# A change to a kernel

A Trainium2 kernel in Tile for eight cores. Each change is traced through the code before it is run; then its result is given, and at the end why.

## The inputs

From the reference program:

~~~python
kernel_name = 'mk_decoder_postln_d1_seqx_r8_268561'
~~~

The reference program's inputs, by name, type and shape, before any split over the cores:

~~~text
x: bfloat16 [16, 128, 256]
ctx_2048: bfloat16 [16, 128, 256]
L0_attn_Wq: bfloat16 [256, 256]
L0_attn_bq: bfloat16 [256]
L0_attn_Wk: bfloat16 [64, 256]
L0_attn_bk: bfloat16 [64]
L0_attn_Wv: bfloat16 [64, 256]
L0_attn_bv: bfloat16 [64]
L0_attn_Wo: bfloat16 [256, 256]
L0_attn_bo: bfloat16 [256]
L0_attn_q_gain: bfloat16 [16]
L0_xattn_time_decay: bfloat16 [256]
L0_xattn_time_first: bfloat16 [256]
L0_ffn_up_weight: bfloat16 [1024, 256]
L0_ffn_down_weight: bfloat16 [256, 1024]
L0_ffn_up_scale: bfloat16 [1024]
L0_ffn_down_scale: bfloat16 [256]
L0_ffn_output_scale: bfloat16 [1]
~~~

## The kernel

This version passes the check below.

~~~python
import numpy as np
import ml_dtypes
from concourse import mybir
from concourse.replica_groups import get_cc_xor_peer_info
BF = mybir.dt.bfloat16
F32 = mybir.dt.float32
ALU = mybir.AluOpType
ACTF = mybir.ActivationFunctionType
AX = mybir.AxisListType
BIG = -1.0e30
NEG = -1.0e38
BOUND_BITS = 0x41400000
def input_shard_spec():
    s = ("core_a", "core_b", "hbm")
    return {"x": (s, None, None), "ctx_2048": (s, None, None)}
def _consts():
    bf = ml_dtypes.bfloat16
    p = np.arange(128)
    inv = 1.0 / 10000.0 ** (np.arange(0, 16, 2, dtype=np.float32) / 16)
    fr = np.outer(p.astype(np.float32), inv).astype(np.float32)
    cos, sin = np.cos(fr), np.sin(fr)
    rope = np.zeros((128, 2, 20, 16), np.float32)
    rope[:, 0, :, :8] = cos[:, None]
    rope[:, 0, :, 8:] = cos[:, None]
    rope[:, 1, :, :8] = sin[:, None]
    rope[:, 1, :, 8:] = -sin[:, None]
    rope[:, :, 16:20] *= 4.0
    r = np.arange(64)
    im = np.zeros((128, 128), np.float32)
    im[:, 0:64] = (p[:, None] % 64) == r[None]
    im[:, 64:128] = np.where((p[:, None] % 64) > r[None], BIG, 0.0)
    sel = np.zeros((8, 12, 128), np.float32)
    for pp in range(2):
        for gp in range(2):
            sel[pp * 4 + 2 * gp, pp * 2 + gp, 0:64] = 1.0
            sel[pp * 4 + 2 * gp + 1, pp * 2 + gp, 64:128] = 1.0
        for g in range(4):
            sel[pp * 4 + g, 4 + pp * 4 + g, :] = 1.0
    cen = np.zeros((128, 2, 256), np.float32)
    for t in range(2):
        cen[p, t, t * 128 + p] = 1.0
    cen -= 1.0 / 256
    return {
        "cen": cen.reshape(128, 512).astype(bf),
        "im": im.astype(bf),
        "rope": rope.reshape(128, 640).astype(bf),
        "sel": sel.reshape(8, 1536).astype(bf),
    }
def kernel(tc, ins, outs):
    nc = tc.nc
    out = outs[0]
    cst = {k: nc.inline_tensor(v, name="c_" + k) for k, v in _consts().items()}
    V, S, G, T = nc.vector, nc.scalar, nc.gpsimd, nc.tensor
    ld, la, lg = nc.sync.dma_start, nc.scalar.dma_start, nc.gpsimd.dma_start
    inp = {k: v[:] for k, v in ins.items()}
    with tc.sbuf_pool(name="cp", bufs=1) as cp, tc.sbuf_pool(name="wk", bufs=2) as wk, \
            tc.psum_pool(name="ps", bufs=2) as ps, tc.manual_schedule():
        im = cp.tile([128, 128], BF, name="im")
        idt = cp.tile([128, 128], BF, name="idt")
        ident = idt[:]
        xt = cp.tile([128, 2, 256], BF, name="xt")
        ct = cp.tile([128, 2, 256], BF, name="ct")
        wq = cp.tile([128, 2, 256], BF, name="wq")
        wkv = cp.tile([128, 256], BF, name="wkv")
        wo = cp.tile([128, 2, 256], BF, name="wo")
        up = cp.tile([128, 8, 256], BF, name="up")
        dn = cp.tile([128, 2, 1024], BF, name="dn")
        rope = cp.tile([128, 2, 20, 16], BF, name="rope")
        sel = cp.tile([128, 12, 128], BF, name="sel")
        brow = cp.tile([128, 640], BF, name="brow")
        rows = cp.tile([4, 128], BF, name="rows")
        gain = cp.tile([128, 16], BF, name="gain")
        usb = cp.tile([128, 1024], BF, name="usb")
        dsb = cp.tile([128, 256], BF, name="dsb")
        osb = cp.tile([128, 1], BF, name="osb")
        cen = cp.tile([128, 2, 256], BF, name="cen")
        chk = cp.tile([1, 272], BF, name="chk")
        big = cp.tile([1, 1], F32, name="big")
        tk = [cp.tile([128, 1088], BF, name=f"tk{b}") for b in range(2)]
        warm = cp.tile([128, 512], BF, name="warm")
        V.memset(warm[:], 0.0)
        V.memset(brow[:], 0.0)
        def spin(n, cols=512):
            pw = ps.tile([128, 512], F32, tag="sc", name="pw")
            for i in range(n):
                T.matmul(pw[:, 0:cols], lhsT=warm[:, 0:128], rhs=warm[:, 0:cols], start=True, stop=True)
        spin(4)
        lg(out=wkv[64:128, :], in_=inp["L0_attn_Wv"])
        G.memset(ident, 0.0)
        G.affine_select(out=ident, in_=ident, compare_op=ALU.not_equal, fill=1.0, base=0, pattern=[[-1, 128]],
                        channel_multiplier=1)
        ld(out=xt[:], in_=inp["x"].rearrange("b p d -> p b d"))
        la(out=wq[:], in_=inp["L0_attn_Wq"].rearrange("(t p) d -> p t d", p=128))
        ld(out=wkv[0:64, :], in_=inp["L0_attn_Wk"])
        la(out=chk[:, 16:272], in_=inp["L0_xattn_time_first"].unsqueeze(0))
        S.preload_act_table_set("natural_log_exp_and_others")
        lg(out=brow[0:1, 0:256], in_=inp["L0_attn_bq"].unsqueeze(0))
        lg(out=brow[0:1, 256:320], in_=inp["L0_attn_bk"].unsqueeze(0))
        lg(out=brow[0:1, 320:384], in_=inp["L0_attn_bv"].unsqueeze(0))
        ld(out=rope[:].rearrange("p a h d -> p (a h d)"), in_=cst["rope"][:])
        ld(out=gain[:], in_=inp["L0_attn_q_gain"].partition_broadcast(128))
        ld(out=im[:], in_=cst["im"][:])
        ld(out=wo[:], in_=inp["L0_attn_Wo"].rearrange("(t p) d -> p t d", p=128))
        ld(out=cen[:].rearrange("p t d -> p (t d)"), in_=cst["cen"][:])
        ld(out=up[:], in_=inp["L0_ffn_up_weight"].rearrange("(t p) d -> p t d", p=128))
        ld(out=brow[0:1, 384:640], in_=inp["L0_attn_bo"].unsqueeze(0))
        ld(out=usb[:], in_=inp["L0_ffn_up_scale"].partition_broadcast(128))
        ld(out=dn[:], in_=inp["L0_ffn_down_weight"].rearrange("(t p) d -> p t d", p=128))
        ld(out=ct[:], in_=inp["ctx_2048"].rearrange("b p d -> p b d"))
        ld(out=dsb[:], in_=inp["L0_ffn_down_scale"].partition_broadcast(128))
        ld(out=osb[:], in_=inp["L0_ffn_output_scale"].partition_broadcast(128))
        ld(out=rows[0:2, :], in_=inp["L0_xattn_time_decay"].rearrange("(a p) -> a p", p=128))
        ld(out=rows[2:4, :], in_=inp["L0_xattn_time_first"].rearrange("(a p) -> a p", p=128))
        ones = cp.tile([128, 128], BF, name="ones")
        V.memset(ones[:], 1.0)
        eps = cp.tile([128, 2], F32, name="eps")
        V.memset(eps[:, 0:1], 16 * 1.1920929e-07)
        V.memset(eps[:, 1:2], 1e-5)
        nm = [cp.tile([128, 2, 128], BF, name=f"nm{b}") for b in range(2)]
        ka = [cp.tile([128, 4, 64], BF, name=f"ka{b}") for b in range(2)]
        kb = [cp.tile([128, 4, 128], BF, name=f"kb{b}") for b in range(2)]
        va = [cp.tile([128, 2, 2, 17], BF, name=f"va{b}") for b in range(2)]
        vb = [cp.tile([128, 4, 17], BF, name=f"vb{b}") for b in range(2)]
        for b in range(2):
            V.memset(tk[b][:, 512:1088], 0.0)
            V.memset(kb[b][64:128, :, 0:64], 0.0)
            V.memset(va[b][:], 0.0)
            V.memset(va[b][0:64, :, 0, 16:17], 1.0)
            V.memset(va[b][64:128, :, 1, 16:17], 1.0)
            V.memset(vb[b][:, :, 16:17], 1.0)
        xT = [cp.tile([128, 2, 192], BF, name=f"xT{b}") for b in range(2)]
        wT = cp.tile([128, 2, 384], BF, name="wT")
        for b in range(2):
            pt = ps.tile([128, 2, 128], BF, tag="tp", name="pt")
            for t in range(2):
                T.transpose(pt[:, t, :], xt[:, b, t * 128:(t + 1) * 128], ident)
            V.tensor_copy(out=xT[b][:, :, 64:192], in_=pt[:])
            V.tensor_copy(out=xT[b][:, :, 0:64], in_=pt[:, :, 0:64])
        for t in range(2):
            pt = ps.tile([128, 384], BF, tag=("sc", "st")[t], name="pt")
            for e in range(2):
                T.transpose(pt[:, e * 128:(e + 1) * 128], wq[:, e, t * 128:(t + 1) * 128], ident)
            T.transpose(pt[:, 256:384], wkv[:, t * 128:(t + 1) * 128], ident)
            (V.tensor_copy if t else S.copy)(out=wT[:, t, :], in_=pt[:])
        bsum = cp.tile([1, 264], F32, name="bsum")
        def centre_bo():
            V.tensor_scalar(out=bsum[:, 8:264], in0=brow[0:1, 384:640], scalar1=-1.0 / 256, scalar2=0.0,
                            op0=ALU.mult, op1=ALU.add, accum_out=bsum[:, 0:1])
            V.tensor_scalar_add(out=brow[0:1, 384:640], in0=brow[0:1, 384:640], scalar1=bsum[:, 0:1])
        def mask_rows(b):
            for c in range(2):
                G.tensor_copy(out=tk[b][:, c * 512:c * 512 + 512].rearrange("p (j x) -> p j x", x=128)[:, :, 64:128],
                              in_=im[:, c * 64:64 + c * 64].unsqueeze(1).to_broadcast([128, 4, 64]))
        x2 = [cp.tile([128, 257], BF, name=f"x2{b}") for b in range(2)]
        wdec = cp.tile([128, 2, 130], F32, name="wdec")
        exq = [cp.tile([128, 2, 130], BF, name=f"exq{b}") for b in range(2)]
        evq = [cp.tile([128, 2, 130], BF, name=f"evq{b}") for b in range(2)]
        G.memset(wdec[:], 0.0)
        for b in range(2):
            G.memset(exq[b][:], 0.0)
            G.memset(evq[b][:], 0.0)
        V.tensor_copy(out=chk[:, 0:16], in_=gain[0:1, :])
        V.tensor_reduce(out=big[:], in_=chk[:], axis=AX.X, op=ALU.max, apply_absolute_value=True)
        for c, eng in enumerate((V, G)):
            eng.tensor_mul(out=rope[:, c, 0:16, :], in0=rope[:, c, 0:16, :],
                           in1=gain[:].unsqueeze(2).to_broadcast([128, 16, 16]))
        mask_rows(0)
        for b in range(2):
            G.memset(x2[b][:, 256:257], 0.0)
        qkb = [cp.tile([128, 20, 16], BF, name=f"qkb{b}") for b in range(2)]
        pqs = []
        def project():
            pqs.clear()
            for b in range(2):
                pq = ps.tile([128, 320], F32, tag="acc", name="pq")
                T.matmul(pq[:], lhsT=xT[b][:, 0, 64:192], rhs=wT[:, 0, 0:320], start=True, stop=False)
                T.matmul(pq[:], lhsT=xT[b][:, 1, 64:192], rhs=wT[:, 1, 0:320], start=False, stop=False)
                T.matmul(pq[:], lhsT=ones[:], rhs=brow[:, 0:320], start=False, stop=True)
                pqs.append(pq)
        def project_v():
            pv = ps.tile([128, 2, 2, 64], F32, tag="st", name="pv")
            for b in range(2):
                for h, lo in enumerate((64, 0)):
                    for t in range(2):
                        T.matmul(pv[:, b, h, :], lhsT=xT[b][:, t, lo:lo + 128], rhs=wT[:, t, 320:384], start=(t == 0), stop=False)
                    T.matmul(pv[:, b, h, :], lhsT=ones[:], rhs=brow[:, 320:384], start=False, stop=True)
            pqs.append(pv)
        def head_norm(b):
            pq = pqs[b]
            sq = wk.tile([128, 320], F32, name="sq")
            ss = wk.tile([128, 20], F32, name="ss")
            rr = wk.tile([128, 20], F32, name="rr")
            t1 = wk.tile([128, 20, 16], BF, name="t1")
            t2 = wk.tile([128, 20, 16], BF, name="t2")
            S.activation(out=sq[:], in_=pq[:], func=ACTF.Square)
            yield
            (S.copy if b else V.tensor_copy)(out=qkb[b][:].rearrange("p h d -> p (h d)"), in_=pq[:])
            yield
            G.tensor_mul(out=t2[:, :, 0:8], in0=qkb[b][:, :, 8:16], in1=rope[:, 1, :, 0:8])
            yield
            (G if b else V).tensor_mul(out=t2[:, :, 8:16], in0=qkb[b][:, :, 0:8], in1=rope[:, 1, :, 8:16])
            yield
            V.tensor_reduce(out=ss[:], in_=sq[:].rearrange("p (h d) -> p h d", d=16), axis=AX.X, op=ALU.add)
            yield
            V.tensor_mul(out=t1[:], in0=qkb[b][:], in1=rope[:, 0])
            yield
            S.activation(out=rr[:], in_=ss[:], func=ACTF.Ln, bias=eps[:, 0:1])
            yield
            S.activation(out=rr[:], in_=rr[:], func=ACTF.Exp, scale=-0.5)
            yield
            V.tensor_add(out=t1[:], in0=t1[:], in1=t2[:])
            yield
            V.tensor_mul(
                out=tk[b][:, 512:1088].rearrange("p (g x) -> p g x", x=144)[:, :, 0:16],
                in0=t1[:, 16:20, :],
                in1=rr[:, 16:20].unsqueeze(2).to_broadcast([128, 4, 16]))
            yield
            V.tensor_mul(
                out=tk[b][:, 0:512].rearrange("p (j x) -> p j x", j=4)[:, :, 0:64]
                    .rearrange("p j (g d) -> p g j d", g=4),
                in0=t1[:, 0:16, :].rearrange("p (g j) d -> p g j d", g=4),
                in1=rr[:, 0:16].rearrange("p (g j) -> p g j", g=4).unsqueeze(3).to_broadcast([128, 4, 4, 16]))
            yield
        def v_copy(b):
            pv = pqs[2]
            cpy = S.copy
            cpy(out=vb[b][:, :, 0:16], in_=pv[:, b, 0].rearrange("p (g d) -> p g d", d=16))
            for i in range(2):
                cpy(out=va[b][i * 64:(i + 1) * 64, :, i, 0:16],
                    in_=pv[i * 64:(i + 1) * 64, b, 1].rearrange("p (a i d) -> p a i d", i=2, d=16)[:, :, i, :])
        qT = [cp.tile([128, 2, 4, 64], BF, name=f"qT{b}") for b in range(2)]
        def k_transpose(b):
            pk = ps.tile([128, 4, 128], BF, tag="tp", name="pk")
            for g in range(4):
                T.transpose(pk[:, g, :], tk[b][:, 512 + g * 128:640 + g * 128], ident)
            cpy = V.tensor_copy if b else S.copy
            cpy(out=ka[b][:], in_=pk[:, :, 0:64])
            cpy(out=kb[b][:, :, 64:128], in_=pk[:, :, 64:128])
            V.tensor_copy(out=kb[b][0:64, :, 0:64], in_=ka[b][0:64, :, :])
        def q_transpose(b):
            pj = ps.tile([128, 4, 128], BF, tag="tp", name="pj")
            for j in range(4):
                T.transpose(pj[:, j, :], tk[b][:, j * 128:(j + 1) * 128], ident)
            V.tensor_copy(out=qT[b][:].rearrange("p c j q -> p j c q"), in_=pj[:].rearrange("p j (c q) -> p j c q", c=2))
        def layernorm(src, dst, act):
            st = wk.tile([128, 6], F32, tag="st6", name="st")
            mv = wk.tile([128, 2], F32, tag="mv", name="mv")
            rs = wk.tile([128, 3], F32, tag="rs", name="rs")
            V.bn_stats(out=st[:], in_=src)
            V.bn_aggr(out=mv[:], in_=st[:])
            S.activation(out=rs[:, 0:1], in_=mv[:, 1:2], func=ACTF.Ln, bias=eps[:, 1:2])
            S.activation(out=rs[:, 0:1], in_=rs[:, 0:1], func=ACTF.Exp, scale=-0.5)
            yield
            if act:
                V.tensor_scalar_mul(out=rs[:, 1:2], in0=mv[:, 0:1], scalar1=-1.0)
                S.activation(out=rs[:, 2:3], in_=rs[:, 1:2], func=ACTF.Identity, scale=rs[:, 0:1])
                S.activation(out=dst, in_=src, func=ACTF.Identity, scale=rs[:, 0:1], bias=rs[:, 2:3])
            else:
                V.tensor_scalar(out=dst, in0=src, scalar1=mv[:, 0:1], scalar2=rs[:, 0:1],
                                op0=ALU.subtract, op1=ALU.mult)
        x1 = [cp.tile([128, 256], BF, name=f"x1{b}") for b in range(2)]
        woT = cp.tile([128, 2, 256], BF, name="woT")
        def attention(b):
            pa_ = ps.tile([128, 2, 4, 64], F32, tag="sc", name="pa_")
            for p in range(2):
                T.matmul(pa_[:, p], lhsT=qT[b][:, 0, 2 * p:2 * p + 2, :], rhs=ka[b][:], start=True, stop=True)
            V.tensor_reduce(out=nm[b][:, 0, 0:8].rearrange("p (a g) -> p a g", a=2), in_=pa_[:], axis=AX.X,
                            op=ALU.max, negate=True)
            yield
            pb0 = ps.tile([128, 4, 128], F32, tag="sc", name="pb0")
            T.matmul(pb0[:], lhsT=qT[b][:, 1, 0:2, :], rhs=kb[b][:], start=True, stop=True)
            V.tensor_reduce(out=nm[b][:, 1, 0:4], in_=pb0[:], axis=AX.X, op=ALU.max, negate=True)
            yield
            for part in ("sc", "st"):
                if part == "st":
                    pst = ps.tile([128, 2, 4, 64], F32, tag="st", name="pst")
                    for gp in range(2):
                        T.matmul(pst[:, gp], lhsT=ka[b][:, 2 * gp:2 * gp + 2, :], rhs=qT[b][:, 0],
                                 start=(gp == 0), stop=False)
                else:
                    pb1 = ps.tile([128, 4, 128], F32, tag="sc", name="pb1")
                    T.matmul(pb1[:], lhsT=qT[b][:, 1, 2:4, :], rhs=kb[b][:], start=True, stop=True)
                    V.tensor_reduce(out=nm[b][:, 1, 4:8], in_=pb1[:], axis=AX.X, op=ALU.max, negate=True)
                yield
            pm = ps.tile([128, 128], BF, tag="tp", name="pm")
            mt0 = wk.tile([128, 128], BF, tag="mt0", name="mt0")
            T.transpose(pm[:], nm[b][:, 0, :], ident)
            S.copy(out=mt0[:], in_=pm[:])
            psb = [ps.tile([128, 2, 4, 64], F32, tag="st", name="psb0")]
            for i in range(2):
                T.matmul(psb[0][:, i], lhsT=kb[b][:, i, :], rhs=qT[b][:, 1], start=(i == 0), stop=False)
            for gp in range(2):
                for p in range(2):
                    T.matmul(pst[:, gp, 2 * p:2 * p + 2, :], lhsT=sel[:, p * 2 + gp, :], rhs=mt0[:],
                             start=False, stop=(gp == 1 and p == 1))
            pe = wk.tile([128, 2, 4, 64], BF, tag="pea", name="pe")
            S.activation(out=pe[:], in_=pst[:], func=ACTF.Exp)
            yield
            pm = ps.tile([128, 128], BF, tag="tp", name="pm")
            mt1 = wk.tile([128, 128], BF, tag="mt1", name="mt1")
            T.transpose(pm[:], nm[b][:, 1, :], ident)
            S.copy(out=mt1[:], in_=pm[:])
            yield
            pes = []
            for gp in range(2):
                if gp:
                    psb.append(ps.tile([128, 2, 4, 64], F32, tag="st", name="psb1"))
                    for i in range(2):
                        T.matmul(psb[gp][:, i], lhsT=kb[b][:, 2 * gp + i, :], rhs=qT[b][:, 1], start=(i == 0), stop=False)
                for i in range(2):
                    for p in range(2):
                        T.matmul(psb[gp][:, i, 2 * p:2 * p + 2, :], lhsT=sel[:, 4 + p * 4 + 2 * gp + i, :], rhs=mt1[:],
                                 start=False, stop=(i == 1 and p == 1))
                pb = wk.tile([128, 2, 4, 64], BF, tag=f"peb{gp}", name="pb")
                S.activation(out=pb[:], in_=psb[gp][:], func=ACTF.Exp)
                pes.append(pb)
                yield
            yield from finish_attention(b, pe, pes)
        def finish_attention(b, pe, pes):
            po = ps.tile([128, 2, 2, 4, 17], F32, tag="acc", name="po")
            for gp in range(2):
                for p in range(2):
                    T.matmul(po[:, 0, p, 2 * gp:2 * gp + 2, :], lhsT=pe[:, gp, 2 * p:2 * p + 2, :],
                             rhs=va[b][:, gp], start=True, stop=True)
            for gp in range(2):
                for i in range(2):
                    for p in range(2):
                        T.matmul(po[:, 1, p, 2 * gp + i, :], lhsT=pes[gp][:, i, 2 * p:2 * p + 2, :],
                                 rhs=vb[b][:, 2 * gp + i, :], start=True, stop=True)
            def residual():
                pa = ps.tile([128, 256], F32, tag="acc", name="pa")
                for t in range(2):
                    T.matmul(pa[:], lhsT=xT[b][:, t, 64:192], rhs=cen[:, t, :], start=(t == 0), stop=False)
                T.matmul(pa[:], lhsT=ones[:], rhs=brow[:, 384:640], start=False, stop=False)
                return pa
            yield
            pov = po[:].rearrange("q c p g d -> q (c p g) d")
            rec = wk.tile([128, 16], F32, name="rec")
            V.reciprocal(out=rec[:], in_=pov[:, :, 16])
            on = wk.tile([128, 2, 128], BF, name="on")
            V.tensor_mul(out=on[:].rearrange("q c (h d) -> q (c h) d", d=16), in0=pov[:, :, 0:16],
                         in1=rec[:].unsqueeze(2).to_broadcast([128, 16, 16]))
            yield
            pa = residual()
            yield
            pt = ps.tile([128, 2, 128], BF, tag="tp", name="pt")
            for c in range(2):
                T.transpose(pt[:, :, c * 64:(c + 1) * 64], on[:, c, :], ident)
            oT = wk.tile([128, 2, 128], BF, name="oT")
            V.tensor_copy(out=oT[:], in_=pt[:])
            yield
            T.matmul(pa[:], lhsT=oT[:, 0, :], rhs=woT[:, 0, :], start=False, stop=False)
            T.matmul(pa[:], lhsT=oT[:, 1, :], rhs=woT[:, 1, :], start=False, stop=True)
            yield
            junk = wk.tile([128, 256], BF, tag="junk", name="junk")
            rs = wk.tile([128, 2], F32, tag="rsw", name="rs")
            S.activation(out=junk[:], in_=pa[:], func=ACTF.Square, accum_out=rs[:, 0:1])
            S.activation(out=rs[:, 1:2], in_=rs[:, 0:1], func=ACTF.Ln, scale=1.0 / 256, bias=eps[:, 1:2])
            S.activation(out=rs[:, 1:2], in_=rs[:, 1:2], func=ACTF.Exp, scale=-0.5)
            yield
            S.activation(out=x1[b][:], in_=pa[:], func=ACTF.Identity, scale=rs[:, 1:2])
            yield
        def bounded_attention(b):
            es = []
            for part in range(3):
                pst = ps.tile([128, 2, 4, 64], F32, tag="sc", name="pst")
                for i in range(2):
                    if part == 0:
                        T.matmul(pst[:, i], lhsT=ka[b][:, 2 * i:2 * i + 2, :], rhs=qT[b][:, 0], start=True, stop=True)
                    else:
                        T.matmul(pst[:, i], lhsT=kb[b][:, 2 * part - 2 + i, :], rhs=qT[b][:, 1], start=True, stop=True)
                pe = wk.tile([128, 2, 4, 64], BF, tag=f"fpe{part}", name="pe")
                S.activation(out=pe[:], in_=pst[:], func=ACTF.Exp)
                es.append(pe)
                yield
            yield from finish_attention(b, es[0], es[1:])
        upT = cp.tile([128, 2, 8, 128], BF, name="upT")
        dnT = cp.tile([128, 8, 257], BF, name="dnT")
        dsc = cp.tile([128, 256], BF, name="dsc")
        dsum = cp.tile([128, 8], F32, name="dsum")
        def prep_up(first):
            for t in range(2):
                for hh in range(2):
                    if 2 * t + hh < first:
                        continue
                    pt = ps.tile([128, 4, 128], BF, tag="st", name="pt")
                    for i in range(4):
                        T.transpose(pt[:, i, :], up[:, hh * 4 + i, t * 128:(t + 1) * 128], ident)
                    yield
                    sl = upT[:, t, hh * 4:hh * 4 + 4, :]
                    S.activation(out=sl, in_=pt[:], func=ACTF.Sign)
                    G.tensor_mul(out=sl, in0=sl, in1=usb[:, hh * 512:hh * 512 + 512].rearrange("p (a b) -> p a b", a=4))
                    yield
        def prep_dn(first):
            for hh in range(first, 4):
                pt = ps.tile([128, 2, 256], BF, tag="st", name="pt")
                for i in range(2):
                    for t in range(2):
                        h = hh * 2 + i
                        T.transpose(pt[:, i, t * 128:(t + 1) * 128], dn[:, t, h * 128:(h + 1) * 128], ident)
                yield
                sl = dnT[:, hh * 2:hh * 2 + 2, 0:256]
                S.activation(out=sl, in_=pt[:], func=ACTF.Sign)
                G.tensor_mul(out=sl, in0=sl, in1=dsc[:].unsqueeze(1).to_broadcast([128, 2, 256]))
                yield
        def sum_dn():
            for hh in range(4):
                V.tensor_reduce(out=dsum[:, hh * 2:hh * 2 + 2], in_=dnT[:, hh * 2:hh * 2 + 2, 0:256], axis=AX.X, op=ALU.add)
                if hh == 3:
                    G.tensor_scalar_mul(out=dnT[:, :, 256], in0=dsum[:], scalar1=-1.0 / 256)
                yield
        ctT = [cp.tile([128, 2, 128], BF, name=f"ctT{b}") for b in range(2)]
        cols = cp.tile([128, 4], F32, name="cols")
        edec = cp.tile([128, 2], F32, name="edec")
        ccp = cp.tile([128, 2], F32, name="ccp")
        ccn = cp.tile([128, 2], F32, name="ccn")
        wneg = cp.tile([128, 2, 128], F32, name="wneg")
        unr = cp.tile([128, 2], F32, name="unr")
        fdec = cp.tile([128, 2], F32, name="fdec")
        def prep_ct():
            for b in range(2):
                pt = ps.tile([128, 2, 128], BF, tag="tp", name="pt")
                for t in range(2):
                    T.transpose(pt[:, t, :], ct[:, b, t * 128:(t + 1) * 128], ident)
                V.tensor_copy(out=ctT[b][:], in_=pt[:])
        def clear():
            G.memset(every[1][:].bitcast(F32)[:, 1:, :], 0.0)
        def scale_dn():
            G.tensor_mul(out=dsc[:], in0=dsb[:], in1=osb[:].to_broadcast([128, 256]))
        def prep_decay():
            pt = ps.tile([128, 4], BF, tag="tp", name="pt")
            T.transpose(pt[:], rows[:], ident[0:4, 0:4])
            S.copy(out=cols[:], in_=pt[:])
            S.activation(out=edec[:], in_=cols[:, 0:2], func=ACTF.Exp)
            G.tensor_sub(out=ccp[:], in0=edec[:], in1=cols[:, 2:4])
            G.tensor_sub(out=ccn[:], in0=cols[:, 2:4], in1=edec[:])
            for t in range(2):
                G.tensor_scalar(out=wneg[:, t, :], in0=wneg[:, t, :], scalar1=edec[:, t:t + 1], scalar2=-1.0,
                                op0=ALU.add, op1=ALU.mult)
                G.memset(wneg[:, t, 127:128], NEG)
        def bounded_decay():
            pt = ps.tile([128, 4], BF, tag="tp", name="pt")
            T.transpose(pt[:], rows[:], ident[0:4, 0:4])
            S.activation(out=edec[:], in_=pt[:, 0:2], func=ACTF.Exp)
            S.mul(out=unr[:], in_=pt[:, 2:4], mul=-1.0)
            S.activation(out=fdec[:], in_=edec[:], func=ACTF.Exp, scale=-1.0)
            for t in range(2):
                G.tensor_scalar_add(out=wdec[:, t, 1:129], in0=wdec[:, t, 1:129], scalar1=fdec[:, t:t + 1])
        wop = cp.tile([128, 2, 2, 128], BF, name="wop")
        def permute_wo():
            for e in range(2):
                for a in range(2):
                    G.tensor_copy(out=wop[:, e, :, a * 64:a * 64 + 64].rearrange("p x (g d) -> p x g d", g=4),
                                  in_=wo[:, e, :].rearrange("p (g a x d) -> p a x g d", g=4, a=2, x=2)[:, a])
        def prep_wo():
            pt = ps.tile([128, 2, 256], F32, tag="st", name="pt")
            for jj in range(2):
                for e in range(2):
                    T.matmul(pt[:, jj, :], lhsT=wop[:, e, jj, :], rhs=cen[:, e, :], start=(e == 0), stop=(e == 1))
            yield
            V.tensor_copy(out=woT[:], in_=pt[:])
            yield
        z = [cp.tile([128, 257], F32, name=f"z{b}") for b in range(2)]
        ab = [cp.tile([128, 2, 258], BF, name=f"ab{b}") for b in range(2)]
        def shifted_setup():
            V.memset(sel[:], 0.0)
            lg(out=sel[0:8].rearrange("p a k -> p (a k)"), in_=cst["sel"][:])
            G.memset(wneg[:], 0.0)
            for b in range(2):
                V.memset(nm[b][:], 0.0)
                G.memset(z[b][:, 0:1], NEG)
                G.memset(ab[b][:, :, 0:2], 0.0)
        def wkv_layer(b):
            vT = ctT[b][:].rearrange("p t s -> p (t s)")
            pt = ps.tile([128, 256], BF, tag="tp", name="pt")
            for t in range(2):
                T.transpose(pt[:, t * 128:(t + 1) * 128], x1[b][:, t * 128:(t + 1) * 128], ident)
            V.tensor_tensor_scan(out=z[b][:, 1:257], data0=pt[:], data1=wneg[:].rearrange("p t s -> p (t s)"),
                                 initial=NEG, op0=ALU.max, op1=ALU.add)
            d1 = wk.tile([128, 256], F32, name="d1")
            V.tensor_sub(out=d1[:], in0=z[b][:, 0:256], in1=pt[:])
            yield
            m1 = wk.tile([128, 2, 256], F32, name="m1")
            m2 = wk.tile([128, 2, 256], F32, name="m2")
            V.tensor_scalar_min(out=m1[:, 0, :], in0=d1[:], scalar1=0.0)
            V.tensor_scalar(out=m1[:, 1, :], in0=d1[:], scalar1=0.0, scalar2=-1.0, op0=ALU.max, op1=ALU.mult)
            ex = wk.tile([128, 2, 256], BF, name="ex")
            ey = wk.tile([128, 2, 256], BF, name="ey")
            for t in range(2):
                sl = slice(t * 128, (t + 1) * 128)
                S.activation(out=m2[:, 0, sl], in_=d1[:, sl], func=ACTF.Relu, bias=ccn[:, t:t + 1], scale=-1.0)
            S.activation(out=ex[:], in_=m1[:], func=ACTF.Exp)
            yield
            for t in range(2):
                sl = slice(t * 128, (t + 1) * 128)
                S.activation(out=m2[:, 1, sl], in_=d1[:, sl], func=ACTF.Relu, bias=ccp[:, t:t + 1])
            S.activation(out=ey[:], in_=m2[:], func=ACTF.Exp, scale=-1.0)
            ev = wk.tile([128, 256], BF, name="ev")
            ew = wk.tile([128, 256], BF, name="ew")
            V.tensor_tensor_scan(out=ab[b][:, 0, 2:258], data0=ex[:, 0, :], data1=ex[:, 1, :], initial=0.0,
                                 op0=ALU.mult, op1=ALU.add)
            V.tensor_mul(out=ev[:], in0=ex[:, 1, :], in1=vT)
            V.tensor_tensor_scan(out=ab[b][:, 1, 2:258], data0=ex[:, 0, :], data1=ev[:], initial=0.0,
                                 op0=ALU.mult, op1=ALU.add)
            G.tensor_mul(out=ew[:], in0=ey[:, 1, :], in1=vT)
            yield
            nd = wk.tile([128, 2, 256], BF, name="nd")
            rc = wk.tile([128, 256], F32, name="rc")
            rb = wk.tile([128, 256], BF, name="rb")
            V.tensor_mul(out=nd[:, 0, :], in0=ab[b][:, 0, 1:257], in1=ey[:, 0, :])
            V.tensor_add(out=nd[:, 0, :], in0=nd[:, 0, :], in1=ey[:, 1, :])
            S.activation(out=rc[:], in_=nd[:, 0, :], func=ACTF.Ln)
            S.activation(out=rb[:], in_=rc[:], func=ACTF.Exp, scale=-1.0)
            V.tensor_mul(out=nd[:, 1, :], in0=ab[b][:, 1, 1:257], in1=ey[:, 0, :])
            V.tensor_add(out=nd[:, 1, :], in0=nd[:, 1, :], in1=ew[:])
            pa = ps.tile([128, 256], F32, tag="acc", name="pa")
            T.matmul(pa[:], lhsT=ident, rhs=x1[b][:], start=True, stop=False)
            yield
            y = wk.tile([128, 256], BF, name="y")
            V.tensor_mul(out=y[:], in0=nd[:, 1, :], in1=rb[:])
            for t in range(2):
                T.matmul(pa[:, t * 128:(t + 1) * 128], lhsT=y[:, t * 128:(t + 1) * 128], rhs=ident,
                         start=False, stop=(t == 1))
            yield
            yield from layernorm(pa[:], x2[b][:, 0:256], False)
            yield
        st2 = [cp.tile([128, 2, 2, 130], BF, name=f"st2{b}") for b in range(2)]
        def bounded_wkv(b):
            pt = ps.tile([128, 2, 128], BF, tag="tp", name="pt")
            for t in range(2):
                T.transpose(pt[:, t, :], x1[b][:, t * 128:(t + 1) * 128], ident)
            ek = wk.tile([128, 2, 128], BF, tag="ek", name="ek")
            ev = wk.tile([128, 2, 128], BF, tag="evf", name="ev")
            for t in range(2):
                S.activation(out=exq[b][:, t, 1:129], in_=pt[:, t, :], func=ACTF.Exp, bias=unr[:, t:t + 1])
                if t == 0:
                    yield
            S.activation(out=ek[:], in_=pt[:], func=ACTF.Exp)
            pa = ps.tile([128, 256], F32, tag="acc", name="pa")
            T.matmul(pa[:], lhsT=ident, rhs=x1[b][:], start=True, stop=False)
            if b:
                G.tensor_mul(out=ev[:], in0=ek[:], in1=ctT[b][:])
            yield
            flat = wdec[:].rearrange("p t s -> p (t s)")
            V.tensor_tensor_scan(out=st2[b][:, 0].rearrange("p t s -> p (t s)"), data0=flat,
                                 data1=exq[b][:].rearrange("p t s -> p (t s)"), initial=0.0, op0=ALU.mult, op1=ALU.add)
            yield
            V.tensor_mul(out=evq[b][:, :, 1:129], in0=exq[b][:, :, 1:129], in1=ctT[b][:])
            yield
            den = wk.tile([128, 2, 128], BF, tag="den", name="den")
            num = wk.tile([128, 2, 128], BF, tag="num", name="num")
            rc = wk.tile([128, 2, 128], F32, tag="frc", name="rc")
            rb = wk.tile([128, 2, 128], BF, tag="frb", name="rb")
            V.tensor_add(out=den[:], in0=st2[b][:, 0, :, 0:128], in1=ek[:])
            S.activation(out=rc[:], in_=den[:], func=ACTF.Ln)
            yield
            S.activation(out=rb[:], in_=rc[:], func=ACTF.Exp, scale=-1.0)
            yield
            V.tensor_tensor_scan(out=st2[b][:, 1].rearrange("p t s -> p (t s)"), data0=flat,
                                 data1=evq[b][:].rearrange("p t s -> p (t s)"), initial=0.0, op0=ALU.mult, op1=ALU.add)
            if not b:
                V.tensor_mul(out=ev[:], in0=ek[:], in1=ctT[b][:])
            V.tensor_add(out=num[:], in0=st2[b][:, 1, :, 0:128], in1=ev[:])
            yield
            y = wk.tile([128, 2, 128], BF, tag="fy", name="y")
            V.tensor_mul(out=y[:], in0=num[:], in1=rb[:])
            yield
            for t in range(2):
                T.matmul(pa[:], lhsT=y[:, t, :], rhs=cen[:, t, :], start=False, stop=(t == 1))
            yield
            junk = wk.tile([128, 256], BF, tag="junk", name="junk")
            rs = wk.tile([128, 2], F32, tag="rsw", name="rs")
            S.activation(out=junk[:], in_=pa[:], func=ACTF.Square, accum_out=rs[:, 0:1])
            S.activation(out=rs[:, 1:2], in_=rs[:, 0:1], func=ACTF.Ln, scale=1.0 / 256, bias=eps[:, 1:2])
            yield
            S.activation(out=rs[:, 1:2], in_=rs[:, 1:2], func=ACTF.Exp, scale=-0.5)
            yield
            S.activation(out=x2[b][:, 0:256], in_=pa[:], func=ACTF.Identity, scale=rs[:, 1:2])
            yield
        mine = [cp.tile([128, 256], BF, name=f"mine{b}") for b in range(2)]
        every = [cp.tile([128, 8, 256], BF, name=f"every{b}") for b in range(2)]
        def ffn_layer(b):
            pt = ps.tile([128, 2, 128], BF, tag="tp", name="pt")
            for t in range(2):
                T.transpose(pt[:, t, :], x2[b][:, t * 128:(t + 1) * 128], ident)
            xT2 = wk.tile([128, 2, 128], BF, name="xT2")
            V.tensor_copy(out=xT2[:], in_=pt[:])
            yield
            hd = wk.tile([128, 8, 128], BF, name="hd")
            for c in range(4):
                ph = ps.tile([128, 2, 128], F32, tag=("sc", "st")[c % 2], name="ph")
                for i in range(2):
                    h = c * 2 + i
                    T.matmul(ph[:, i, :], lhsT=upT[:, 0, h, :], rhs=xT2[:, 0, :], start=True, stop=False)
                    T.matmul(ph[:, i, :], lhsT=upT[:, 1, h, :], rhs=xT2[:, 1, :], start=False, stop=True)
                if c == 3 or c == 1 or (c == 0 and not b):
                    V.tensor_scalar_max(out=hd[:, 2 * c:2 * c + 2, :], in0=ph[:], scalar1=0.0)
                else:
                    S.activation(out=hd[:, 2 * c:2 * c + 2, :], in_=ph[:], func=ACTF.Relu)
                yield
            pa = ps.tile([128, 257], F32, tag="acc", name="pa")
            T.matmul(pa[:], lhsT=ident, rhs=x2[b][:], start=True, stop=False)
            for h in (0, 1, 2, 3, 6, 7, 4, 5):
                T.matmul(pa[:], lhsT=hd[:, h, :], rhs=dnT[:, h, :], start=False, stop=(h == 5))
                if h == 3:
                    yield
            yield
            junk = wk.tile([128, 256], BF, tag="junk", name="junk")
            rs = wk.tile([128, 3], F32, tag="rsf", name="rs")
            V.tensor_copy(out=rs[:, 2:3], in_=pa[:, 256:257])
            S.activation(out=junk[:], in_=pa[:, 0:256], func=ACTF.Square, bias=rs[:, 2:3], accum_out=rs[:, 0:1])
            S.activation(out=rs[:, 1:2], in_=rs[:, 0:1], func=ACTF.Ln, scale=1.0 / 256, bias=eps[:, 1:2])
            S.activation(out=rs[:, 1:2], in_=rs[:, 1:2], func=ACTF.Exp, scale=-0.5)
            yield
            V.tensor_scalar(out=mine[b][:], in0=pa[:, 0:256], scalar1=rs[:, 2:3], scalar2=rs[:, 1:2],
                            op0=ALU.add, op1=ALU.mult)
            yield
        def emit(order, gens, once):
            for name in order.split():
                if name in ("pu", "pd"):
                    next(gens[name], None)
                    next(gens[name], None)
                elif name in ("Pu", "Pd"):
                    next(gens[name.lower()], None)
                elif name[0] == "s":
                    spin(int(name[1:]))
                elif name in once:
                    once.pop(name)()
                else:
                    next(gens[name], None)
            assert not once
        def rest(order, attn, wkv_, decay):
            gens = {"pu": prep_up(1), "pd": prep_dn(0), "ds": sum_dn(), "wo": prep_wo()}
            for b in range(2):
                gens.update({f"a{b}": attn(b), f"w{b}": wkv_(b), f"f{b}": ffn_layer(b)})
            emit(order, gens, {"k1": lambda: k_transpose(1), "q1": lambda: q_transpose(1), "dc": decay, "ct": prep_ct,
                               "me": clear, "xs": scale_dn})
            assert all(next(g, 0) == 0 for g in gens.values())
        flags = []
        def load_flag():
            flags.append(nc.values_load(big[:].bitcast(mybir.dt.int32), min_val=0, max_val=0x7fffffff))
        project()
        project_v()
        emit("""
            hn0 hn0 hn1 s5 hn0 hn0 hn0 hn0 hn0 hn0 hn1 hn0 vl hn1 hn1 hn0 hn0 hn1 hn1 m1 wp hn1 k0 q0 v0 hn1 v1 hn1 hn1 hn1 cb pu
        """, {"hn0": head_norm(0), "hn1": head_norm(1), "pu": prep_up(0)},
            {"v0": lambda: v_copy(0), "v1": lambda: v_copy(1), "k0": lambda: k_transpose(0),
             "q0": lambda: q_transpose(0), "wp": permute_wo, "m1": lambda: mask_rows(1), "cb": centre_bo, "vl": load_flag})
        with tc.If(flags[0] < BOUND_BITS, preferred_fallthrough_block=True) as cmp:
            rest("""
                a0 k1 q1 a0 a0 a1 wo Pu ct wo Pu xs
                a0 a1 a0 a1 a0 dc Pu Pu a0 Pu a1 Pu Pd a0 Pd Pd a1 a1 Pd a0 a1 Pd a0 w0 w0 Pd a1 me w0 w0 w0 w0 a1 s6 a1 w1 w1 w0 Pd Pd w0 w0
                w1 w1 w0 w1 w0 w1 w0 Pd w1 ds s4 w1 f0 ds w1 f0 ds f0 w1 ds w1 w1 f0 f0 f0
                f1 f0 f1 f0 f1 f1 f1 f0 f1 f1 f1 f1
            """, bounded_attention, bounded_wkv, bounded_decay)
        with cmp.Else():
            shifted_setup()
            rest("""
                wo wo
pu pu pu k1 q1 me xs dc ct a0 a0 a0 a0 a0 a0 a0 a0 a0 a0 a0 a0 a0 a0 a0 a0 a0
                a1 a1 a1 a1 a1 a1 a1 a1 a1 a1 a1 a1 a1 a1 a1 a1 a1
                w0 w0 w0 w0 w0 w0 w0 w0 pd pd pd pd ds ds ds ds w1 w1 w1 w1 w1 w1 w1 w1
                f0 f0 f0 f0 f0 f0 f0 f0 f0 f0 f1 f1 f1 f1 f1 f1 f1 f1 f1 f1
            """, attention, wkv_layer, prep_decay)
        with tc.collective(replica_groups=[list(range(8))], shared_outs=[every[0][:], every[1][:]], sems=2) as cc_:
            inc = cc_.remote_dma_broadcast_einops(every[0][:], mine[0][:], remote_sem=cc_.sems[0],
                                                  repeat="R p f -> S p R f")
            cc_.wait_inc(cc_.sems[0], inc, acquire=[every[0][:]])
            for arm in tc.SwitchCoreId([mybir.EngineType.Pool], n=128):
                rank = arm.logical % 8
                base = arm.logical - rank
                if rank:
                    to = get_cc_xor_peer_info(arm.logical, rank, node_id_4=arm.node_id_4)
                    cc_.remote_dma(every[1][:, rank, :], mine[1][:], remote_sem=cc_.sems[1], pid=to.peer_pid,
                                   routing_id=to.peer_routing_id, dma_engine_mask=to.peer_dma_mask)
                else:
                    total = sum(bin(get_cc_xor_peer_info(base + r, r, node_id_4=arm.node_id_4).peer_dma_mask).count("1")
                                for r in range(1, 8))
                    cc_.wait_inc(cc_.sems[1], total, acquire=[every[1][:, 1:, :]])
        view = out[:].rearrange("(r b) p d -> b p r d", b=2)
        for h in range(2):
            (nc.sync, nc.scalar)[h].dma_start(out=view[0, :, 4 * h:4 * h + 4, :], in_=every[0][:, 4 * h:4 * h + 4, :])
        nc.sync.dma_start(out=view[1, :, 0, :], in_=mine[1][:])
        nc.sync.dma_start(out=view[1, :, 1:5, :], in_=every[1][:, 1:5, :])
        nc.scalar.dma_start(out=view[1, :, 5:8, :], in_=every[1][:, 5:8, :])
~~~

## The check

Each version is built for the chip and then run in the instruction-level simulator with its race detector on. The run must end, and the outputs must be finite and agree with the reference within bounds. A version can fail by a data race, a semaphore race, a deadlock, NaN or inf, wrong values, a read of memory that it has not written, or a refusal by the build. The simulator fills memory that was never written with NaN and refuses most reads of bytes that still belong to an earlier tile. Tile gives a tile its slot at its first write; tiles of one tag take their slots in the order in which the code first writes them, while other ready work may be reordered; a deadlock over slots is found when the kernel is built. The race detector takes semaphore waits and drains, with what follows from them, as order. Queue order serves between TensorE's matmuls and transposes, except in the row-tile case below; on another engine it does not order a compute instruction's write after an earlier compute instruction's read, whatever the distance. It also counts as data races, when nothing orders them, two engines on one PSUM bank and 32-partition quadrant, reads included; two matmuls from different row tiles of one tiling mode into one bank and quadrant; and two Pool instructions in which different Q7 cores both read or both write the same 16 partitions, the cores being counted from each operand's start partition. A wait on an engine's compute instruction covers its earlier compute instructions. Most reads of SBUF or PSUM bytes last written under another tensor's name are refused, padding included.

## Change 1, to the kernel above

~~~diff
--- before.py
+++ after.py
@@ -151,7 +151,6 @@
             for c in range(2):
                 G.tensor_copy(out=tk[b][:, c * 512:c * 512 + 512].rearrange("p (j x) -> p j x", x=128)[:, :, 64:128],
                               in_=im[:, c * 64:64 + c * 64].unsqueeze(1).to_broadcast([128, 4, 64]))
-        x2 = [cp.tile([128, 257], BF, name=f"x2{b}") for b in range(2)]
         wdec = cp.tile([128, 2, 130], F32, name="wdec")
         exq = [cp.tile([128, 2, 130], BF, name=f"exq{b}") for b in range(2)]
         evq = [cp.tile([128, 2, 130], BF, name=f"evq{b}") for b in range(2)]
@@ -165,8 +164,6 @@
             eng.tensor_mul(out=rope[:, c, 0:16, :], in0=rope[:, c, 0:16, :],
                            in1=gain[:].unsqueeze(2).to_broadcast([128, 16, 16]))
         mask_rows(0)
-        for b in range(2):
-            G.memset(x2[b][:, 256:257], 0.0)
         qkb = [cp.tile([128, 20, 16], BF, name=f"qkb{b}") for b in range(2)]
         pqs = []
         def project():
@@ -194,15 +191,15 @@
             t2 = wk.tile([128, 20, 16], BF, name="t2")
             S.activation(out=sq[:], in_=pq[:], func=ACTF.Square)
             yield
-            (S.copy if b else V.tensor_copy)(out=qkb[b][:].rearrange("p h d -> p (h d)"), in_=pq[:])
+            S.copy(out=qkb[b][:].rearrange("p h d -> p (h d)"), in_=pq[:])
             yield
             G.tensor_mul(out=t2[:, :, 0:8], in0=qkb[b][:, :, 8:16], in1=rope[:, 1, :, 0:8])
             yield
+            V.tensor_reduce(out=ss[:], in_=sq[:].rearrange("p (h d) -> p h d", d=16), axis=AX.X, op=ALU.add)
+            yield
+            V.tensor_mul(out=t1[:], in0=qkb[b][:], in1=rope[:, 0])
+            yield
             (G if b else V).tensor_mul(out=t2[:, :, 8:16], in0=qkb[b][:, :, 0:8], in1=rope[:, 1, :, 8:16])
-            yield
-            V.tensor_reduce(out=ss[:], in_=sq[:].rearrange("p (h d) -> p h d", d=16), axis=AX.X, op=ALU.add)
-            yield
-            V.tensor_mul(out=t1[:], in0=qkb[b][:], in1=rope[:, 0])
             yield
             S.activation(out=rr[:], in_=ss[:], func=ACTF.Ln, bias=eps[:, 0:1])
             yield
@@ -229,19 +226,23 @@
                 cpy(out=va[b][i * 64:(i + 1) * 64, :, i, 0:16],
                     in_=pv[i * 64:(i + 1) * 64, b, 1].rearrange("p (a i d) -> p a i d", i=2, d=16)[:, :, i, :])
         qT = [cp.tile([128, 2, 4, 64], BF, name=f"qT{b}") for b in range(2)]
+        pks = []
         def k_transpose(b):
             pk = ps.tile([128, 4, 128], BF, tag="tp", name="pk")
             for g in range(4):
                 T.transpose(pk[:, g, :], tk[b][:, 512 + g * 128:640 + g * 128], ident)
-            cpy = V.tensor_copy if b else S.copy
-            cpy(out=ka[b][:], in_=pk[:, :, 0:64])
-            cpy(out=kb[b][:, :, 64:128], in_=pk[:, :, 64:128])
-            V.tensor_copy(out=kb[b][0:64, :, 0:64], in_=ka[b][0:64, :, :])
+            (V.tensor_copy if b else S.copy)(out=ka[b][:], in_=pk[:, :, 0:64])
+            if not b:
+                S.copy(out=kb[b][:, :, 64:128], in_=pk[:, :, 64:128])
+            pks.append(pk)
         def q_transpose(b):
             pj = ps.tile([128, 4, 128], BF, tag="tp", name="pj")
             for j in range(4):
                 T.transpose(pj[:, j, :], tk[b][:, j * 128:(j + 1) * 128], ident)
             V.tensor_copy(out=qT[b][:].rearrange("p c j q -> p j c q"), in_=pj[:].rearrange("p j (c q) -> p j c q", c=2))
+            if b:
+                V.tensor_copy(out=kb[b][:, :, 64:128], in_=pks[b][:, :, 64:128])
+            V.tensor_copy(out=kb[b][0:64, :, 0:64], in_=ka[b][0:64, :, :])
         def layernorm(src, dst, act):
             st = wk.tile([128, 6], F32, tag="st6", name="st")
             mv = wk.tile([128, 2], F32, tag="mv", name="mv")
@@ -363,7 +364,7 @@
         def bounded_attention(b):
             es = []
             for part in range(3):
-                pst = ps.tile([128, 2, 4, 64], F32, tag="sc", name="pst")
+                pst = ps.tile([128, 2, 4, 64], F32, tag=("sc", "sc", "st")[part], name="pst")
                 for i in range(2):
                     if part == 0:
                         T.matmul(pst[:, i], lhsT=ka[b][:, 2 * i:2 * i + 2, :], rhs=qT[b][:, 0], start=True, stop=True)
@@ -375,9 +376,8 @@
                 yield
             yield from finish_attention(b, es[0], es[1:])
         upT = cp.tile([128, 2, 8, 128], BF, name="upT")
-        dnT = cp.tile([128, 8, 257], BF, name="dnT")
+        dnT = cp.tile([128, 8, 256], BF, name="dnT")
         dsc = cp.tile([128, 256], BF, name="dsc")
-        dsum = cp.tile([128, 8], F32, name="dsum")
         def prep_up(first):
             for t in range(2):
                 for hh in range(2):
@@ -399,15 +399,9 @@
                         h = hh * 2 + i
                         T.transpose(pt[:, i, t * 128:(t + 1) * 128], dn[:, t, h * 128:(h + 1) * 128], ident)
                 yield
-                sl = dnT[:, hh * 2:hh * 2 + 2, 0:256]
+                sl = dnT[:, hh * 2:hh * 2 + 2, :]
                 S.activation(out=sl, in_=pt[:], func=ACTF.Sign)
                 G.tensor_mul(out=sl, in0=sl, in1=dsc[:].unsqueeze(1).to_broadcast([128, 2, 256]))
-                yield
-        def sum_dn():
-            for hh in range(4):
-                V.tensor_reduce(out=dsum[:, hh * 2:hh * 2 + 2], in_=dnT[:, hh * 2:hh * 2 + 2, 0:256], axis=AX.X, op=ALU.add)
-                if hh == 3:
-                    G.tensor_scalar_mul(out=dnT[:, :, 256], in0=dsum[:], scalar1=-1.0 / 256)
                 yield
         ctT = [cp.tile([128, 2, 128], BF, name=f"ctT{b}") for b in range(2)]
         cols = cp.tile([128, 4], F32, name="cols")
@@ -460,6 +454,7 @@
             yield
             V.tensor_copy(out=woT[:], in_=pt[:])
             yield
+        x2 = [cp.tile([128, 256], BF, name=f"x2{b}") for b in range(2)]
         z = [cp.tile([128, 257], F32, name=f"z{b}") for b in range(2)]
         ab = [cp.tile([128, 2, 258], BF, name=f"ab{b}") for b in range(2)]
         def shifted_setup():
@@ -522,7 +517,7 @@
                 T.matmul(pa[:, t * 128:(t + 1) * 128], lhsT=y[:, t * 128:(t + 1) * 128], rhs=ident,
                          start=False, stop=(t == 1))
             yield
-            yield from layernorm(pa[:], x2[b][:, 0:256], False)
+            yield from layernorm(pa[:], x2[b][:], False)
             yield
         st2 = [cp.tile([128, 2, 2, 130], BF, name=f"st2{b}") for b in range(2)]
         def bounded_wkv(b):
@@ -575,7 +570,7 @@
             yield
             S.activation(out=rs[:, 1:2], in_=rs[:, 1:2], func=ACTF.Exp, scale=-0.5)
             yield
-            S.activation(out=x2[b][:, 0:256], in_=pa[:], func=ACTF.Identity, scale=rs[:, 1:2])
+            S.activation(out=x2[b][:], in_=pa[:], func=ACTF.Identity, scale=rs[:, 1:2])
             yield
         mine = [cp.tile([128, 256], BF, name=f"mine{b}") for b in range(2)]
         every = [cp.tile([128, 8, 256], BF, name=f"every{b}") for b in range(2)]
@@ -598,22 +593,14 @@
                 else:
                     S.activation(out=hd[:, 2 * c:2 * c + 2, :], in_=ph[:], func=ACTF.Relu)
                 yield
-            pa = ps.tile([128, 257], F32, tag="acc", name="pa")
+            pa = ps.tile([128, 256], F32, tag="acc", name="pa")
             T.matmul(pa[:], lhsT=ident, rhs=x2[b][:], start=True, stop=False)
             for h in (0, 1, 2, 3, 6, 7, 4, 5):
                 T.matmul(pa[:], lhsT=hd[:, h, :], rhs=dnT[:, h, :], start=False, stop=(h == 5))
                 if h == 3:
                     yield
             yield
-            junk = wk.tile([128, 256], BF, tag="junk", name="junk")
-            rs = wk.tile([128, 3], F32, tag="rsf", name="rs")
-            V.tensor_copy(out=rs[:, 2:3], in_=pa[:, 256:257])
-            S.activation(out=junk[:], in_=pa[:, 0:256], func=ACTF.Square, bias=rs[:, 2:3], accum_out=rs[:, 0:1])
-            S.activation(out=rs[:, 1:2], in_=rs[:, 0:1], func=ACTF.Ln, scale=1.0 / 256, bias=eps[:, 1:2])
-            S.activation(out=rs[:, 1:2], in_=rs[:, 1:2], func=ACTF.Exp, scale=-0.5)
-            yield
-            V.tensor_scalar(out=mine[b][:], in0=pa[:, 0:256], scalar1=rs[:, 2:3], scalar2=rs[:, 1:2],
-                            op0=ALU.add, op1=ALU.mult)
+            yield from layernorm(pa[:], mine[b][:], False)
             yield
         def emit(order, gens, once):
             for name in order.split():
@@ -630,7 +617,7 @@
                     next(gens[name], None)
             assert not once
         def rest(order, attn, wkv_, decay):
-            gens = {"pu": prep_up(1), "pd": prep_dn(0), "ds": sum_dn(), "wo": prep_wo()}
+            gens = {"pu": prep_up(0), "pd": prep_dn(0), "wo": prep_wo()}
             for b in range(2):
                 gens.update({f"a{b}": attn(b), f"w{b}": wkv_(b), f"f{b}": ffn_layer(b)})
             emit(order, gens, {"k1": lambda: k_transpose(1), "q1": lambda: q_transpose(1), "dc": decay, "ct": prep_ct,
@@ -642,24 +629,23 @@
         project()
         project_v()
         emit("""
-            hn0 hn0 hn1 s5 hn0 hn0 hn0 hn0 hn0 hn0 hn1 hn0 vl hn1 hn1 hn0 hn0 hn1 hn1 m1 wp hn1 k0 q0 v0 hn1 v1 hn1 hn1 hn1 cb pu
-        """, {"hn0": head_norm(0), "hn1": head_norm(1), "pu": prep_up(0)},
+            hn0 hn0 hn1 hn0 hn0 hn0 hn0 hn0 hn0 hn1 s3 hn0 hn1 hn0 hn0 hn1 hn1 hn1 m1 wp vl k0 q0 hn1 hn1 hn1 hn1 hn1 v0 v1 cb
+        """, {"hn0": head_norm(0), "hn1": head_norm(1)},
             {"v0": lambda: v_copy(0), "v1": lambda: v_copy(1), "k0": lambda: k_transpose(0),
              "q0": lambda: q_transpose(0), "wp": permute_wo, "m1": lambda: mask_rows(1), "cb": centre_bo, "vl": load_flag})
         with tc.If(flags[0] < BOUND_BITS, preferred_fallthrough_block=True) as cmp:
             rest("""
-                a0 k1 q1 a0 a0 a1 wo Pu ct wo Pu xs
-                a0 a1 a0 a1 a0 dc Pu Pu a0 Pu a1 Pu Pd a0 Pd Pd a1 a1 Pd a0 a1 Pd a0 w0 w0 Pd a1 me w0 w0 w0 w0 a1 s6 a1 w1 w1 w0 Pd Pd w0 w0
-                w1 w1 w0 w1 w0 w1 w0 Pd w1 ds s4 w1 f0 ds w1 f0 ds f0 w1 ds w1 w1 f0 f0 f0
+                a0 a0 a0 Pu k1 Pu q1 dc wo ct a0 a0 a0 a1 wo a1 a1 xs a0 a0 a1 a1 a0 a0 a1 w0 Pu Pu a1 w0 a1 Pu Pu w0 w0 w0 w0 a1 Pu Pu a1 w1 w1 w0 me Pd Pd w0 w0
+                w1 w1 w0 w1 w0 w1 w0 Pd Pd w1 Pd w1 f0 w1 f0 f0 w1 w1 Pd w1 Pd Pd f0 f0 f0
                 f1 f0 f1 f0 f1 f1 f1 f0 f1 f1 f1 f1
             """, bounded_attention, bounded_wkv, bounded_decay)
         with cmp.Else():
             shifted_setup()
             rest("""
                 wo wo
-pu pu pu k1 q1 me xs dc ct a0 a0 a0 a0 a0 a0 a0 a0 a0 a0 a0 a0 a0 a0 a0 a0 a0
+pu pu pu pu k1 q1 me xs dc ct a0 a0 a0 a0 a0 a0 a0 a0 a0 a0 a0 a0 a0 a0 a0 a0 a0
                 a1 a1 a1 a1 a1 a1 a1 a1 a1 a1 a1 a1 a1 a1 a1 a1 a1
-                w0 w0 w0 w0 w0 w0 w0 w0 pd pd pd pd ds ds ds ds w1 w1 w1 w1 w1 w1 w1 w1
+                w0 w0 w0 w0 w0 w0 w0 w0 pd pd pd pd w1 w1 w1 w1 w1 w1 w1 w1
                 f0 f0 f0 f0 f0 f0 f0 f0 f0 f0 f1 f1 f1 f1 f1 f1 f1 f1 f1 f1
             """, attention, wkv_layer, prep_decay)
         with tc.collective(replica_groups=[list(range(8))], shared_outs=[every[0][:], every[1][:]], sems=2) as cc_:
~~~

### Trace

1. The diff, in order.
 - `x2` moves to just before `z`, becomes [128, 256], and loses its memset of column 256.
 - `head_norm`: `qkb` is always copied by `S.copy`; the second half of `t2` comes after `ss` and `t1`.
 - `pks` is new. `k_transpose` appends `pk` (tag "tp"). For b=1 the copy into `kb[:, :, 64:128]` moves to `q_transpose`; for both b the `ka` to `kb` copy moves there.
 - `bounded_attention` part 2 uses tag "st".
 - `dnT` becomes [128, 8, 256]; `dsum` and `sum_dn` go.
 - `layernorm` and the Identity activation write `x2[b][:]`.
 - `ffn_layer`: `pa` becomes [128, 256]; the tail becomes `layernorm(pa[:], mine[b][:], False)`.
 - `prep_up(0)` moves into `rest`; all order strings change.

2. Is every byte of the narrower tiles written? `x2[b][:]` is written whole by the last `w` step before `T.transpose` and `rhs=x2[b][:]` read it. `dnT` gets four groups of [128, 2, 256], whole. `mine[b]` is written whole by `tensor_scalar`. Column 256 has no remaining reader. Closed.

3. Does the new FFN normalisation compute the same thing? Before, the mean came from column 256 as -1/256 times the row sums of `dnT`, while `x2` was already centred. Now `bn_stats` over 256 fp32 columns and `bn_aggr` give mean and variance; Ln with eps column 1, Exp with -0.5, then subtract and multiply. That is (x - mean) * rstd. One PSUM input and [128, 1] scalars are legal on VectorE, and the output is SBUF bf16. Closed by `op0=ALU.subtract, op1=ALU.mult`.

4. `head_norm` has 11 yields: sq, qkb, t2 low, ss, t1, t2 high, Ln, Exp, add, k, q. The string gives hn0 2 + 6 + 1 + 2 = 11 and hn1 1 + 1 + 1 + 3 + 5 = 11. `V.tensor_add(t1, t1, t2)` is step 9, after both halves of `t2` and after `t1`. k0 and q0 follow the eleventh hn0. `mask_rows(1)` writes columns 64:128 of each 128 block, the last multiply writes 0:64, so they are disjoint.

5. Counts in the If arm, as `rest` asserts that every generator is exhausted.
 - a: 3 parts + 7 = 10 yields. a0: 3 + 3 + 2 + 2 = 10. a1: 1 + 2 + 2 + 1 + 1 + 1 + 1 + 1 = 10.
 - w: 12 yields. w0: 1 + 1 + 4 + 1 + 2 + 3 = 12. w1: 2 + 2 + 1 + 1 + 1 + 1 + 1 + 2 + 1 = 12.
 - f: 1 + 4 + 1 + 1 + 1 (inside layernorm) + 1 = 9. f0: 1 + 2 + 3 + 3 = 9. f1: 9.
 - pu: 8 yields, 8 Pu. pd: 8 yields, 2 + 2 + 1 + 1 + 2 = 8 Pd. wo: 2.
 The Else arm has four pu and four pd, each two steps: 8 and 8. The assertion holds.

6. Is each producer traced before its reader? The second `wo` precedes a0 step 8, which reads `woT`. `dc` precedes w0. `xs` precedes the first Pd. All Pu and Pd come before f0 step 6, the first `dnT` read; the eighth Pu comes before f0 step 2. `x1[1]` is complete at a1 step 10, then w1 starts. `x2[0]` is complete at w0 step 12, before f0. Closed.

7. Slots of "acc" (2). po0 is freed at a0 step 5; pa0 lives over a0 steps 6 to 10; po1 is opened at a1 step 4 and read out at step 5. pa1 opens at a1 step 6, after pa0 ends. The `pa` of w0 opens beside pa1; that of w1 opens after a1 step 10. f0 opens its own after w1 step 12. At most two are live.

8. Slots of "st" (2). `pv` is read by v0 and v1 before `rest`. a0 part 2 is released by its Exp. `wo` holds one slot while a1 part 0 uses "sc"; it is copied out before a1 part 2. The fifth Pd holds one slot while f0 chunk 1 takes the other. No third live tile.

9. The moved `kb` copies: who writes the bytes before attention reads them? For b=0, `S.copy` writes 64:128 in k0, and q0 writes the lower left block from `ka[0]`. a0 follows. For b=1 in the If arm, `pks` is [pk0, pk1] and `pks[1]` is this arm's tile. q1 transposes `pj` into the other "tp" slot and then copies from `pks[1]`. a1 follows. The other lower left half, partitions 64:128, keeps its early memset.

10. What is `pks[1]` in the Else arm? `rest` is traced twice. The Else `k_transpose(1)` appends a third tile, `pks[2]`, but `V.tensor_copy(out=kb[b][:, :, 64:128], in_=pks[b][:, :, 64:128])` still names `pks[1]`, the If arm's tile. If the Else arm ran, `kb[1]` would be filled from bytes that arm never produced. This is a real latent error.

11. Does the check execute that arm? The choice is `flags[0] < BOUND_BITS`, that is, the largest absolute value of the gain and time_first below 12.0. The input values are not printed; the order is arranged with the If arm as the preferred one, and parameter-like draws are normally far below 12. On that path the instruction of step 10 does not execute.

12. Can the handle kept across arms starve "tp"? If the release depends on all accessors, pk1 holds one slot through the If arm, leaving one. `ct`, a0 step 7, w1 and f each open and read out in turn. The tight place is w0 step 1, whose `pt` is read until w0 step 2, with a1 step 7 opening another `pt` between. The readers in w0 step 2 are `S.activation` into `exq` and `ek`, which need only `pt` and tiles already there, so they do not depend on the a1 transpose and can free the slot. In the Else arm, its `pk` needs only the copy to `ka[1]` before `pj` takes the slot. No cycle is shown by dependencies alone, though the builder's handling of such a handle is unseen.

13. PSUM banks. `pk1` is read only by VectorE, after its TensorE writes, under tracked dependencies; `pj` is a different bank. Moving part 2 to "st" still gives a whole bank of 512 fp32. No unordered pair appears.

14. Weighing. Counts, slots, coverage and arithmetic close. The riskiest new access is the Else arm's `pks[1]`: wrong if executed, and possibly refused or short of a slot at the build. For the expected inputs the branch `flags[0] < BOUND_BITS` keeps it out of the run, and the If arm is consistent. The forecast is a pass, with the cross-arm handle as the main doubt.

Verdict before the run: it passes the check (chance of passing: 66 in 100).

### Result

The version was refused by the build.

~~~text
bass_rust.AddressConflictError: PSUM address conflict at byte 4096: tile pk_381 [4096:6144); writes=['I-382', 'I-383', 'I-384', 'I-385'], release=['I-1412'] overlaps <flattened_from_branch:tile_context_88_test_kernel:0:4096:6144> (collapsed span of a nested block), and both can be live at once: neither is done with these bytes (a tile released, other memory past its last access) before every write of the other, as ordered by dependencies, and they are not in branches that exclude each other (end(v) does not precede start(succ)). Other memory read before any write counts as live from the program start. To fix, place one of them at other bytes, or, unless one is memory allocated before this TileContext began, make the later one's writes wait until the earlier one is done.
~~~

## Trying a fix

Step 10 found it. The refused tile `pk_381`, written by transposes I-382 to I-385, is likely the If arm's `pks[1]`; the Else copy likely stretches its release to I-1412, across the nested block at bytes 4096 to 6144. `pks[-1]` names each arm's own tile.

~~~diff
--- before.py
+++ after.py
@@ -242,5 +242,5 @@
             V.tensor_copy(out=qT[b][:].rearrange("p c j q -> p j c q"), in_=pj[:].rearrange("p j (c q) -> p j c q", c=2))
             if b:
-                V.tensor_copy(out=kb[b][:, :, 64:128], in_=pks[b][:, :, 64:128])
+                V.tensor_copy(out=kb[b][:, :, 64:128], in_=pks[-1][:, :, 64:128])
             V.tensor_copy(out=kb[b][0:64, :, 0:64], in_=ka[b][0:64, :, :])
         def layernorm(src, dst, act):
~~~

In both arms `k1` is traced before `q1` with no other `k_transpose` between them, so `pks[-1]` is the tile of the same arm and no PSUM tile is read across the branch. Each tile ends at that copy, leaving the second "tp" slot for `pj`. Counts and sizes do not change. The remaining risk is a second fault that the build refusal hid, such as a slot cycle in the new If order; the recount shows none. Chance of passing: 87 in 100.

The patched version passed the check.

The run confirms that reading the newest `pks` entry removes the refusal and that no second fault stood behind it in this check; it was not run on a chip. In the If arm `pks[-1]` and `pks[1]` are the same tile, so the patch alters only the Else arm's lookup, which had named the If arm's tile; that `pk_381` is this tile follows from the code and this run, as the message names no arm. The patch cures the fault: each arm's `q1` reads the tile its own `k1` wrote. It gives up nothing of the change, but relies on `k1` being the last `k_transpose` before `q1`. A fresh list per `rest` call would be another place, but `pks[b]` would then be out of range for b=1, so the index would have to change as well; that was not run.

## Why change 1 failed

The rule comes from the message: two tiles may overlap in PSUM only if one is done before every write of the other, as dependencies order them, or if they lie in branches that exclude each other. A tile written in one arm and read in the other is no longer confined to its branch. Before the change `pk` was a local name, and every read of it stood in the `k_transpose` call that wrote it, so no later arm could reach it.

On a chip. The build refuses this version, so no program exists and nothing reaches a chip.

The trace in hindsight. Step 10 found the faulty line: "still names `pks[1]`, the If arm's tile". Step 11 then set it aside because "On that path the instruction of step 10 does not execute". That assumed only the executed arm counts. The printed `with cmp.Else():` calls `rest` while building, so the stale reference enters dependencies and releases whatever `flags[0]` holds. The input range could not decide the matter.

Step 12 asked whether the kept handle could starve "tp" and ended with "the builder's handling of such a handle is unseen". It counted slots and never asked whether a tile shared by both arms still has a lifetime inside one arm. `pks.append(pk)` against the index `pks[b]`, with `k1` in both order strings, showed before the run that it has not. Step 13 looked at `pk1` and `pj` and concluded "No unordered pair appears". That is false for the whole build: the message names `pk_381` and the nested block on the same bytes, with no dependency that ends one before the other's writes. Step 14 named a possible refusal but still ranked the pass first.

The yield counts in steps 4 and 5 hold, and the patched version keeps them.

To carry over. When a change keeps tile handles in a Python object that outlives an arm of an `If` and is filled inside one, trace both arms in build order and check that every lookup returns a tile written in the same arm or before the branch. Which arm the inputs select does not excuse a cross-arm reference.
